# A change to a kernel

A Trainium2 kernel in raw Bass. Each change is traced through the code before it is run; then its result is given, and at the end why.

## The inputs

From the reference program:

~~~python
kernel_name = 'mk_gnn_resnorm_d1_gnn_r8_8cd8c2'
_drawn_inputs = setup_inputs
def setup_inputs(seed: int=0):
    np.random.seed(seed)
    _w = jnp.asarray
    def _rec_inputs():
        import jax
        import jax.numpy as jnp
        _gk = jax.random.key(seed)
        x = -0.000202 + 1 * jax.random.normal(jax.random.fold_in(_gk, 1), (6250, 128), jnp.float32)
        _s = jax.random.randint(jax.random.fold_in(_gk, 2), (100000,), 0, 6250, jnp.int32)
        _d = jax.random.randint(jax.random.fold_in(_gk, 3), (100000,), 0, 6250, jnp.int32)
        _loop = jnp.arange(6250, dtype=jnp.int32)
        src = jnp.concatenate([_s, _d, _loop])
        dst = jnp.concatenate([_d, _s, _loop])
        _o = jnp.argsort(dst, stable=True)
        src = src[_o]
        dst = dst[_o]
        edge_attr_128 = -6.47781e-05 + 0.999943 * jax.random.normal(jax.random.fold_in(_gk, 11), (206250, 128), jnp.float32)
        return (x, src, dst, edge_attr_128)
    x, src, dst, edge_attr_128 = _rec_inputs()
    def _L0_gnn_setup():
        import jax, jax.numpy as jnp
        import numpy as np
        N_NODES = 6250
        N_EDGES = 200000
        F = 128
        UNITS = 128
        def leaky_relu2(x):
            return jnp.where(x > 0, x, 0.2 * x)
        def glorot(key, shape):
            lim = np.sqrt(6.0 / (shape[0] + shape[1]))
            return jax.random.uniform(key, shape, jnp.float32, -lim, lim)
        key = jax.random.key(seed)
        ks = jax.random.split(key, 8)
        node = jax.random.normal(ks[0], (N_NODES, F), jnp.float32)
        edge = jax.random.normal(ks[1], (N_EDGES, F), jnp.float32)
        edge_index = jax.random.randint(ks[2], (N_EDGES, 2), 0, N_NODES, jnp.int64)
        W_lin = glorot(ks[3], (F, UNITS))
        b_lin = jnp.zeros((UNITS,), jnp.float32)
        W_att = glorot(ks[4], (2 * F, UNITS))
        b_att = jnp.zeros((UNITS,), jnp.float32)
        w_alpha = glorot(ks[5], (UNITS, 1))
        return {'node': node, 'edge': edge, 'edge_index': edge_index, 'W_lin': W_lin, 'b_lin': b_lin, 'W_att': W_att, 'b_att': b_att, 'w_alpha': w_alpha}
    _L0_gnn_all = _L0_gnn_setup()
    _L0_gnn_in = {k: v for k, v in _L0_gnn_all.items() if k in ('W_lin', 'b_lin', 'W_att', 'b_att', 'w_alpha')}
    del _L0_gnn_all
    return {'x': x, 'src': src, 'dst': dst, 'edge_attr_128': edge_attr_128, 'L0_gnn_W_lin': _L0_gnn_in['W_lin'], 'L0_gnn_b_lin': _L0_gnn_in['b_lin'], 'L0_gnn_W_att': _L0_gnn_in['W_att'], 'L0_gnn_b_att': _L0_gnn_in['b_att'], 'L0_gnn_w_alpha': _L0_gnn_in['w_alpha']}
def setup_inputs(seed=0):
    import zlib
    import numpy as np
    out = dict(_drawn_inputs(seed))
    spreads = {'L0_gnn_b_lin': (0.0, 0.1), 'L0_gnn_b_att': (0.0, 0.8)}
    factors = {}
    for name, (base, spread) in spreads.items():
        noise = np.random.default_rng([zlib.crc32(name.encode()), seed]).standard_normal(out[name].shape)
        drawn = base * np.exp(spread * noise) if base else spread * noise
        out[name] = jnp.asarray(drawn.astype(out[name].dtype))
    for name, factor in factors.items():
        out[name] = (out[name] * factor).astype(out[name].dtype)
    return out
~~~

## The kernel

This version passes the check below. Parts that the changes do not touch are left out, as marked.

~~~python
from contextlib import ExitStack
import concourse.bass as bass
from concourse import mybir
F32 = mybir.dt.float32
BF16 = mybir.dt.bfloat16
I32 = mybir.dt.int32
ALU = mybir.AluOpType
ACT = mybir.ActivationFunctionType
AX_X = mybir.AxisListType.X
P = 128
BIG = float(2.0 ** 100)
LOW = float(2.0 ** 90)
EPS = 1e-5
SLOPE = 0.2
def gnn_kernel(nc, x, src, dst, w_lin, b_lin, w_att, b_att, w_alpha, out):
    N, F = x.shape
    E = src.shape[0]
    NB = -(-N // P)
    TAIL = N - (NB - 1) * P
    C = 4
    CHUNK = C * P
    PER = 4
    UNIT = P
    U = 8
    R = 2 * F + 1
    ONES = 2 * F
    W = 512
# ... lines 28 to 34 stand in the diff
    PC = PROWS * W // P
    PAD_ROW = NB * P
    SENDER_BITS = 13
    BLOCK_BITS = SENDER_BITS + UNIT_BITS
    MARK = 1 << 30
# ... lines 40 to 46 stand in the diff
    FULL_ROWS = P - LEFT_ROWS
    FROM = [0] + [W * P + n * FULL_ROWS * W for n in range(OPEN)]
    E_L = E - FROM[OPEN]
    ROWS_L, REST_L = E_L // W, E_L % W
    LEFT_AT = [None] + [FULL_ROWS] * (OPEN - 1) + [ROWS_L + 1]
    PADS_FROM = LEFT_AT[OPEN] + LEFT_ROWS
    NL = -(-((E_L + LEFT * UNIT + PAD_PLACES) // UNIT) // PER)
    NCHS = [NO] * OPEN + [NL]
    BEGIN = [NO * s for s in range(SETS)]
# ... lines 56 to 79 stand in the diff
    ROWS_EACH = 8
    ROW_CHUNKS = -(-UNIT // ROWS_EACH)
    RING_S = 2
    COUNTS_S = 4
# ... lines 84 to 91 stand in the diff
    run_ends = [None] + [run_ends_of(s) for s in range(1, SETS)]
    SORT_FROM, SORTED_AT = [None, 1], [None]
# ... lines 94 to 112 stand in the diff
    TOTALS_AT = SORT_FROM[OPEN] + PREPARING + COUNTING + 1
    RAW_AT, LAST_AT, COUNT_AT = 12, 20, 23
    entry_at = {BEGIN[s] + 2: s for s in range(OPEN)}
# ... lines 116 to 118 left out
    GROUP = KEPT // GROUPS
# ... lines 120 to 125 left out
    come = [0] * NCH
    for k in range(NCH):
        come[k] = (come[k - U] if k >= U else 0) + 16 * len(units_by_pool[k])
# ... lines 129 to 138 stand in the diff
        if k in boundary_at:
            for kind in ("group", "lows", "old"):
                s = boundary_at[k]
# ... lines 142 to 150 stand in the diff
    sorted_dram = [nc.dram_tensor(f"windows{s}", [WINDOWS, UNIT], F32, kind="Internal").ap() for s in range(OPEN)]
    lanes_dram = [nc.dram_tensor(f"lane_list{s}", [P * W], BF16, kind="Internal").ap() for s in range(SETS)]
    with ExitStack() as ctx:
        def sb(name, shape, dt):
            return ctx.enter_context(nc.sbuf_tensor(name, shape, dt))
        def psum(name, shape, dt):
            return ctx.enter_context(nc.psum_tensor(name, shape, dt))
        def sem(name):
            return ctx.enter_context(nc.semaphore(name))
        identf = sb("identf", [P, P], F32)
        identb = sb("identb", [P, P], BF16)
# ... lines 162 to 168 stand in the diff
        bit_i = sb("bit_i", [P, 1], I32)
# ... lines 170 to 180 left out
        single_at = sb("single_at", [P, 2, UNIT], I32)
        single_rows = sb("single_rows", [P, RING_S, R], F32)
        keys_i = sb("keys", [P, 2, W], I32)
        keys = keys_i[:].bitcast(F32)
        rows_of = sb("rows_of", [P, W], F32)
# ... lines 186 to 189 left out
        senders = sb("senders", [P, 2, W], I32)
        blocks = sb("blocks", [P, KEPT], I32)
# ... lines 192 to 206 stand in the diff
        is_last = sb("is_last", [P, GROUPS], F32)
# ... lines 208 to 214 left out
        counting = sb("counting", [P, W], BF16)
# ... lines 216 to 222 stand in the diff
        block_i = sb("block_i", [P, NB + 1], I32)
        block_f = sb("block_f", [P, NB + 1], F32)
# ... lines 225 to 241 left out
        packed = sb("packed", [1, NCH], I32)
        lanes_all = sb("lanes_all", [P, LANE_RING, CHUNK], BF16)
# ... lines 244 to 250 stand in the diff
        sloped = sb("sloped", [P, 2, CHUNK], F32)
# ... lines 252 to 264 left out
        turned_ps = psum("turned_ps", [P, 4 * CHUNK], F32)
        aside = turned_ps[:, 0:CHUNK]
        weights_ps = turned_ps[:, CHUNK:2 * CHUNK]
# ... lines 268 to 273 left out
        columns_i = columns[:].bitcast(I32)
        senders_of = senders[:].rearrange("q s (c n) -> q s n c", n=P)
# ... lines 276 to 278 left out
        filled = sem("filled")
        emptied = sem("emptied")
        consts = sem("consts")
        consts_v = sem("consts_v")
# ... lines 283 to 292 left out
        counted = sem("counted")
# ... lines 294 to 299 left out
        compared = [sem(f"compared{s}") for s in range(SETS)]
        run_done = [sem(f"run_done{s}") for s in range(SETS)]
        turned = sem("turned")
        turn_out = sem("turn_out")
# ... lines 304 to 309 stand in the diff
        firsts_in = [sem(f"firsts_in{s}") for s in range(OPEN)]
        lanes_made = sem("lanes_made")
        lanes_ready = sem("lanes_ready")
        lanes_stored = [sem(f"lanes_stored{s}") for s in range(SETS)]
        lanes_in = [sem(f"lanes_in{r}") for r in range(LANE_RING)]
        unpacked = sem("unpacked")
        blocks_ready = sem("blocks_ready")
# ... lines 317 to 329 left out
        qv_stored = [sem("qv_stored0"), sem("qv_stored1")]
# ... lines 331 to 337 stand in the diff
        gathered = [sem(f"gathered{r}") for r in range(U)]
# ... lines 339 to 351 left out
        high_sums_done = sem("high_sums_done")
# ... lines 353 to 363 left out
        stored = sem("stored")
# ... lines 365 to 371 stand in the diff
        LAST_V = 4
        assert BATCHES[-1][1] * BY == NB
# ... lines 374 to 389 left out
        def place(k):
            s = min(k // NO, OPEN)
            return s, k - BEGIN[s]
        block = ctx.enter_context(nc.Block())
        @block.sync
        def _(sp):
# ... lines 396 to 474 left out
            def fetch_rows(k):
# ... lines 476 to 478 left out
                s, row = place(single_of[n])
                first = k % ROW_CHUNKS * ROWS_EACH
                if first == 0:
# ... lines 482 to 493 stand in the diff
            for k in range(NCH):
# ... lines 495 to 510 left out
        def _(pool):
            g = nc.gpsimd
            g.iota(block_i[:], pattern=[[1, NB + 1]], base=0, channel_multiplier=0).then_inc(consts, 1)
# ... lines 514 to 525 stand in the diff
            pool.wait_ge(bias_split, 1)
            for at in (low, high):
                g.tensor_tensor(bias_f[at, :], bias_f[at, :], bias_parts[at, :], ALU.subtract).then_inc(bias_split, 1)
# ... lines 529 to 541 left out
            def scatter(s):
# ... lines 543 to 545 left out
                for c in range(PER):
# ... lines 547 to 549 left out
                    ).then_inc(scattered, 16)
            scatter(0)
            pool.wait_ge(qv_stored[0], 16 * (PAIRS - PAIRS // 2))
# ... lines 553 to 566 stand in the diff
                    scatter(scatter_at[k])
                gather(k)
        @block.scalar
        def _(act):
# ... lines 571 to 602 left out
                copy_part(g, 2)
# ... lines 604 to 625 stand in the diff
                act.wait_ge(aside_ps, aside_no[name])
                a.activation(out, ps, ACT.Copy, **more).then_inc(aside_out, 1)
# ... lines 628 to 651 stand in the diff
                    act.wait_ge(leaky_ready, k - 1)
                a.activation(sloped[:, k % 2, :], hidden_ps[:, k % 2, :], ACT.Copy, scale=SLOPE).then_inc(sloped_ready, 1)
# ... lines 654 to 668 left out
            def copy_weights(k):
                act.wait_ge(weights_done, k + 1)
# ... lines 671 to 678 stand in the diff
                slope(k)
# ... lines 680 to 686 stand in the diff
                if k + 4 < NCH:
                    slope(k + 4)
                if k + 1 < NCH:
# ... lines 690 to 707 stand in the diff
                    aside_copy(("totals", OPEN), sign_sums[:], aside[:, 0:NB + 1])
                if k in absent_at:
                    aside_copy(("absent", absent_at[k]), absent[:], aside[0:NB, 0:1], scale=-1.0, bias=1.0)
# ... lines 711 to 742 left out
                                 bias=offset[:, b:b + 1]).then_inc(normed_a, 1)
# ... lines 744 to 750 stand in the diff
            pe.wait_ge(x_in, 32)
# ... lines 752 to 768 left out
            def lessen_p(g, part):
                pe.wait_ge(part_ready, 3 * g + part + 1)
                if part == 0:
                    pe.wait_ge(qv_ready, g + 1)
                for n in range(min(2, NB - 2 * g)):
                    at = (2 * g + n) * F
                    mm = t.matmul(pair_ps[g % 2][:, n, 0:F], minusb[:], p_parts[part][:, at:at + F], start=False,
# ... lines 776 to 792 stand in the diff
                        pe.wait_ge(turn_out, 2 * run + h - 1)
                    for at in range(0, PIECE, P):
                        mm = t.transpose(turned_ps[:, h * CHUNK + at:h * CHUNK + at + P],
                                         keys[:, ends_in[run], h * PIECE + at:h * PIECE + at + P], identf[:])
                    mm.then_inc(turned, 1)
                for g in TABLE_BEHIND.get(run, []):
                    table_pair(g)
            def aside_free(name):
# ... lines 801 to 816 stand in the diff
                for c in range(C):
# ... lines 818 to 824 stand in the diff
            def hidden(k, of):
# ... lines 826 to 894 left out
            def besides(k):
                if k in turn_at:
# ... lines 897 to 901 left out
                    for c in range(C):
                        mm = t.transpose(aside[:, c * P:(c + 1) * P], keys[:, ends_in[run], c * P:(c + 1) * P], identf[:])
# ... lines 904 to 915 stand in the diff
                    s = absent_at[k]
# ... lines 917 to 943 left out
        def _(dve):
            v = nc.vector
            v.memset(bias_f[:], 0.0).then_inc(filled, 1)
            v.memset(x_sb[:, NB - 1, :], 0.0).then_inc(filled, 1)
            v.memset(identf[:], 0.0).then_inc(filled, 1)
# ... lines 949 to 955 stand in the diff
            v.memset(qv_out[:, :, :, ONES:R], 1.0).then_inc(filled, 1)
            v.memset(peaks[:, 0:1], 0.5 * BIG).then_inc(filled, 1)
            dve.wait_ge(consts, 4)
            v.tensor_copy(part_f[:], part_i[:]).then_inc(consts_v, 1)
            v.tensor_copy(window_no[:], window_i[:]).then_inc(consts_v, 1)
            v.tensor_scalar(thresholds[:], block_i[:], -1.0, 0.5, ALU.mult, ALU.add).then_inc(consts_v, 1)
            v.tensor_scalar(bit_i[:], part_i[:], 1, None, ALU.bitwise_and).then_inc(consts_v, 1)
            v.tensor_copy(block_f[:], block_i[:]).then_inc(consts_v, 1)
# ... lines 964 to 970 stand in the diff
            v.tensor_scalar(pad_up[:], pad_col[:], -2.0, float(W - 1), ALU.mult, ALU.add).then_inc(pad_steps, 1)
            v.tensor_scalar(pad_turn[:], pad_row_bit[:], -1.0, 1.0, ALU.mult, ALU.add).then_inc(pad_steps, 1)
            v.tensor_scalar(pad_sign[:], pad_row_bit[:], 2.0, -1.0, ALU.mult, ALU.add).then_inc(pad_steps, 1)
# ... lines 974 to 1006 left out
            def compare_mirrored(src, dst, half):
                ins, outs = [x.rearrange("p (m t d) -> p m t d", t=2, d=half) for x in (src, dst)]
                a, b = ins[:, :, 0, :], ins[:, :, 1, ::-1]
# ... lines 1010 to 1038 stand in the diff
                if s < OPEN:
                    dve.wait_ge(kept_in[s], 16)
                    v.tensor_scalar(bits[0:NO, :], kept_i[0:NO, :], SENDER_BITS, P - 1, ALU.arith_shift_right,
                                    ALU.bitwise_and).then_inc(lanes_made, 1)
# ... lines 1043 to 1051 left out
                else:
# ... lines 1053 to 1057 left out
                    v.tensor_scalar(lane_rows[:], kept_i[:], float(PAD_ROW), float(P), ALU.is_ge, ALU.mult).then_inc(lanes_made, 1)
                    dve.wait_ge(lanes_made, s + 3)
                    v.tensor_tensor(lane_rows[:], lane_rows[:], bits[:], ALU.add).then_inc(lanes_ready, 1)
                    dve.wait_ge(*fetched_in(max(n for k, n in single_no.items() if place(k)[0] == s - 2)))
# ... lines 1062 to 1086 stand in the diff
                for n in (2, 1, 0):
# ... lines 1088 to 1132 left out
            def count_left():
                dve.wait_ge(counts_in, 16)
                v.tensor_scalar(left[:], left[:], BLOCK_BITS, 63, ALU.arith_shift_right, ALU.bitwise_and).then_inc(counted, 1)
# ... lines 1136 to 1150 stand in the diff
                    yield
            def padding():
                dve.wait_ge(aside_out, aside_no["totals", OPEN])
# ... lines 1154 to 1185 left out
            def sort_in_loop(s):
# ... lines 1187 to 1202 left out
                for n, (phase, stage) in enumerate(stages):
# ... lines 1204 to 1206 left out
                    step_of(keys[sorting, now, :], keys[sorting, 1 - now, :], 1 << stage).then_inc(compared[s], 1)
                    done, now = done + 1, 1 - now
                    if n % 2:
# ... lines 1210 to 1223 stand in the diff
                        if run == 0 and n == 0:
                            last = compare_mirrored(src, dst, PIECE)
                        elif run % 2 == 0:
                            last = compare(src, dst, W >> (n + 1))
                        elif n >= phase - LOCAL:
                            last = compare(src, dst, W >> (n - (phase - LOCAL) + 1))
                        else:
                            last = compare(src, dst, 1 << (phase - LOCAL - 1 - n))
                        now = 1 - now
                        if n < stages - 1:
                            last.then_inc(compared[s], 1)
# ... lines 1235 to 1241 stand in the diff
            pack_keys(0, slice(0, P))
            dve.wait_ge(consts_v, 6)
# ... lines 1244 to 1253 left out
            def within(now, done, mirrored=False):
# ... lines 1255 to 1259 left out
                for n in range(small + LEAD):
                    for h, stage in ((0, n), (1, n - LEAD)):
                        if 0 <= stage < small:
# ... lines 1263 to 1268 left out
                            if not end:
                                done += 1
# ... lines 1271 to 1277 stand in the diff
                if run % 2:
                    stages = phase - LOCAL
                    for h in (0, 1):
                        side = [keys[:, n, h * PIECE:(h + 1) * PIECE] for n in (now, 1 - now)]
                        dve.wait_ge(turn_out, 2 * (run - 1) + h + 1)
                        for n in range(stages):
                            if n:
                                dve.wait_ge(compared[0], done)
                            end = n == stages - 1
                            compare(side[n % 2], side[1 - n % 2], 1 << (stages - 1 - n)).then_inc(
# ... lines 1288 to 1295 stand in the diff
                                dve.wait_ge(compared[0], done)
                            end = stage == UNIT_BITS
                            compare(keys[:, now, :], keys[:, 1 - now, :], 1 << stage).then_inc(
                                run_done[0] if end else compared[0], 1)
                            now, done = 1 - now, done if end else done + 1
# ... lines 1301 to 1309 stand in the diff
            dve.wait_ge(blk_packed, 4)
# ... lines 1311 to 1369 left out
            def besides(k):
                nonlocal sorting_now, steps
                for s in range(1, SETS):
                    if k == SORT_FROM[s]:
                        sorting_now, steps = sort_in_loop(s), 0
                    if SORT_FROM[s] <= k <= SORTED_AT[s]:
                        next(sorting_now)
                        steps += 1
# ... lines 1378 to 1384 stand in the diff
                    find_senders(senders_at[k])
# ... lines 1386 to 1475 left out
~~~

## The check

Each version is built for the chip and then run in the instruction-level simulator with its race detector on. The run must end, and the outputs must be finite and agree with the reference within bounds. A version can fail by a data race, a semaphore race, a deadlock, NaN or inf, wrong values, a read of memory that it has not written, or a refusal by the build. The simulator fills memory that was never written with NaN and refuses most reads of bytes that still belong to an earlier tile.

## Change 1, to the kernel above

~~~diff
--- before.py
+++ after.py
@@ -28,7 +28,6 @@
     PIECE = W // 2
     LOCAL = W.bit_length() - 1
     PHASES = LOCAL + P.bit_length() - 1
-    RUNS = 2 * (PHASES - LOCAL)
     UNIT_BITS = UNIT.bit_length() - 1
     PAD_PLACES = NB * (UNIT - 1)
     PROWS = -(-PAD_PLACES // W)
@@ -40,7 +39,8 @@
     OPEN = 3
     SETS = OPEN + 1
     WINDOWS = W * P // UNIT
-    LEFT = NB - 1
+    HALVES = 2
+    LEFT = HALVES * (NB - 1)
     KEPT = WINDOWS - LEFT
     NO = KEPT // PER
     LEFT_ROWS = LEFT * UNIT // W
@@ -56,24 +56,29 @@
     NCH = sum(NCHS)
     EACH_LEFT = LEFT * UNIT // P
     assert F == P and KEPT == NO * PER and LEFT * UNIT == LEFT_ROWS * W and NO <= P and NB <= 50
-    assert 0 < REST_L and PADS_FROM % 2 == 1 and PADS_FROM < 64 < PADS_FROM + PROWS <= P
+    assert 0 < REST_L and PADS_FROM % 2 == 1 and 64 < PADS_FROM < 96 and PADS_FROM + PROWS <= P
     assert PAD_ROW % P == 0 and PAD_ROW + P <= 1 << SENDER_BITS and W == CHUNK
+    def phases_of(s):
+        return PHASES if s == OPEN else PHASES - HALVES.bit_length() + 1
+    def runs_of(s):
+        return 2 * (phases_of(s) - LOCAL)
     def phase_of(run):
         return LOCAL + (run + 1) // 2
-    def stages_of(run):
+    def stages_of(s, run):
         stages = LOCAL if run % 2 == 0 else (run + 1) // 2
-        if run == RUNS - 1:
+        if run == runs_of(s) - 1:
             stages += LOCAL - UNIT_BITS
         return stages
     starts_in, ends_in, now = [], [], 0
-    for run in range(RUNS):
+    for run in range(runs_of(OPEN)):
         starts_in.append(now)
-        now = (now + (LOCAL * (LOCAL + 1) // 2 if run == 0 else stages_of(run))) % 2
+        now = (now + (LOCAL * (LOCAL + 1) // 2 if run == 0 else stages_of(OPEN, run))) % 2
         ends_in.append(now)
         now = 1 - now
-    PAD_AT, SORTED = ends_in[0], ends_in[-1]
+    PAD_AT = ends_in[0]
+    SORTED = [(starts_in[runs_of(s) - 1] + stages_of(s, runs_of(s) - 1)) % 2 for s in range(SETS)]
     PREPARING = 3
-    COUNTING = 6
+    COUNTING = 11
     PADDING = 10
     GAP = 1
     LANE_RING = 4
@@ -84,8 +89,8 @@
     def run_ends_of(s):
         step = PREPARING + LOCAL * (LOCAL - 1) // 4 + (COUNTING + PADDING if s == OPEN else 0)
         ends = []
-        for run in range(RUNS):
-            step += -(-stages_of(run) // 2)
+        for run in range(runs_of(s)):
+            step += -(-stages_of(s, run) // 2)
             ends.append(step - 1)
             step += GAP
         return ends
@@ -94,19 +99,19 @@
     for s in range(1, SETS):
         SORTED_AT.append(SORT_FROM[s] + run_ends[s][-1])
         SORT_FROM.append(SORTED_AT[s] + 14)
-    turn_at = {SORT_FROM[s] + run_ends[s][run] + 1: (s, run) for s in range(1, SETS) for run in range(RUNS - 1)}
+    turn_at = {SORT_FROM[s] + run_ends[s][run] + 1: (s, run) for s in range(1, SETS) for run in range(runs_of(s) - 1)}
     rows_at = {SORTED_AT[s] + 1: s for s in range(1, SETS)}
     windows_at = {SORTED_AT[s] + 2: s for s in range(1, OPEN)}
-    before_at = {SORTED_AT[s] + 3: s for s in range(1, OPEN)}
-    places_at = {SORTED_AT[s] + 4: s for s in range(1, OPEN)}
+    order_at = {SORTED_AT[s] + 3: s for s in range(1, OPEN)}
+    places_at = {SORTED_AT[s] + 4 + n: (s, n) for s in range(1, OPEN) for n in (0, 1)}
     edges_at = {SORTED_AT[s] + 12: s + 1 for s in range(1, OPEN)}
-    scatter_at = {SORTED_AT[s] + 13: s for s in range(1, OPEN)}
-    read_at = {SORTED_AT[s] + 17: s for s in range(1, OPEN)}
+    scatter_at = {SORTED_AT[s] + 14: s for s in range(1, OPEN)}
+    read_at = {SORTED_AT[s] + 18: s for s in range(1, OPEN)}
     left_at = {SORT_FROM[s] + 6: s for s in range(1, SETS)}
-    cols_at = {SORTED_AT[s] + 13: s for s in range(1, OPEN)}
-    lanes_at = {SORTED_AT[s] + (12 if s < OPEN else 3): s for s in range(1, SETS)}
-    store_at = {SORTED_AT[s] + (20 if s < OPEN else 11): s for s in range(1, SETS)}
-    senders_at = {SORTED_AT[s] + (15 if s < OPEN else 4): s for s in range(1, SETS)}
+    cols_at = {SORTED_AT[s] + 14: s for s in range(1, OPEN)}
+    lanes_at = {SORTED_AT[s] + (13 if s < OPEN else 3): s for s in range(1, SETS)}
+    store_at = {SORTED_AT[s] + (21 if s < OPEN else 11): s for s in range(1, SETS)}
+    senders_at = {SORTED_AT[s] + (16 if s < OPEN else 4): s for s in range(1, SETS)}
     blocks_at = {at + 1: s for at, s in senders_at.items()}
     EMPTY_AT = SORTED_AT[OPEN - 1] + 3
     PADS_AT = SORT_FROM[OPEN] + PREPARING + COUNTING + LOCAL * (LOCAL - 1) // 4 + PADDING - 1
@@ -129,10 +134,10 @@
     assert all(at + U + 2 < BEGIN[s] for at, s in senders_at.items())
     assert all(at < BEGIN[s + 1] - 4 for at, s in group_at.items() for s in [s[0]])
     aside_no = {}
-    for name in (("rows", 0), ("before", 0), ("cols", 0)):
+    for name in (("rows", 0), ("order", 0), ("cols", 0)):
         aside_no[name] = len(aside_no) + 1
     for k in range(NCH):
-        for kind, at in (("turn", turn_at), ("rows", rows_at), ("before", before_at), ("cols", cols_at),
+        for kind, at in (("turn", turn_at), ("rows", rows_at), ("order", order_at), ("cols", cols_at),
                          ("totals", {TOTALS_AT: OPEN}), ("absent", absent_at), ("group", group_at)):
             if k in at:
                 aside_no[(kind, at[k])] = len(aside_no) + 1
@@ -142,9 +147,9 @@
                 aside_no[(kind, (s, GROUPS - 1) if kind == "group" else s)] = len(aside_no) + 1
     QUADS = -(-NB // 4)
     PAIRS = -(-NB // 2)
-    TABLE_BEFORE = [0, 1, 2, 3, 4, 5, 6, 7]
-    TABLE_BEHIND = {1: [8, 9], 3: [10, 11], 5: [12, 13], 6: [14], 7: [15, 16], 8: [17], 9: [18, 19], 10: [20], 11: [21, 22], 12: [23]}
-    TABLE_LAST = [24]
+    TABLE_BEFORE = [0, 1, 2, 3, 4, 5, 6]
+    TABLE_BEHIND = {1: [7, 8], 3: [9, 10], 5: [11, 12], 6: [13], 7: [14, 15], 8: [16], 9: [17, 18], 10: [19, 20]}
+    TABLE_LAST = [21, 22, 23, 24]
     table = nc.dram_tensor("qv_table", [(NB + 1) * P, R], F32, kind="Internal").ap()
     flat_table = table.rearrange("n r -> (n r)")
     pads_dram = nc.dram_tensor("pads", [P, PC], F32, kind="Internal").ap()
@@ -162,7 +167,6 @@
         minusb = sb("minusb", [P, P], BF16)
         onesb = sb("onesb", [P, P], BF16)
         other = sb("other", [P, P], BF16)
-        earlier = sb("earlier", [P, P], F32)
         part_f = sb("part_f", [P, 1], F32)
         onesf = sb("onesf", [P, P], F32)
         part_i = sb("part_i", [P, 1], I32)
@@ -192,15 +196,14 @@
         limits = sb("limits", [P, 2, PER], F32)
         limit_blocks = sb("limit_blocks", [P, 2, PER], I32)
         mixed_up = sb("mixed_up", [P, PER], F32)
-        mixed_sum = sb("mixed_sum", [P, PER], F32)
-        mixed_before = sb("mixed_before", [P, PER], F32)
-        mixed_place = sb("mixed_place", [P, PER], F32)
-        before = sb("before", [P, 1], F32)
-        unmoved = sb("unmoved", [P, PER], F32)
+        rank_block = sb("rank_block", [P, PER], F32)
+        rank = sb("rank", [P, PER], F32)
+        ranks = sb("ranks", [P, PER * P], F32)
+        lower = sb("lower", [P, PER * P], BF16)
+        place_f = sb("place_f", [P, PER], F32)
         place_i = sb("place_i", [P, PER], I32)
         window_i = sb("window_i", [P, PER], I32)
         window_no = sb("window_no", [P, PER], F32)
-        window_up = sb("window_up", [P, PER], F32)
         firsts = sb("firsts", [P, 2, GROUPS], I32)
         first_blocks = sb("first_blocks", [P, 2, GROUPS], I32)
         first_f = sb("first_f", [P, GROUPS], F32)
@@ -216,7 +219,7 @@
         signs = sb("signs", [P, NB + 1], F32)
         left = sb("left", [P, EACH_LEFT], I32)
         left_f = sb("left_f", [P, EACH_LEFT], F32)
-        reached = sb("reached", [P, 10, EACH_LEFT], F32)
+        reached = sb("reached", [P, 5, EACH_LEFT], F32)
         left_counts = sb("left_counts", [P, 50], F32)
         all_signs = sb("all_signs", [P, NB + 1], F32)
         thresholds = sb("thresholds", [P, NB + 1], F32)
@@ -244,7 +247,6 @@
         fresh = sb("fresh", [P, NCH * 2 * PER], BF16)
         peaks = sb("peaks", [P, 2 + 2 * KEPT], F32)
         lows = sb("lows", [P, 2 * KEPT], F32)
-        index = sb("index", [P, U, C], I32)
         rows = sb("rows", [P, U, C, R], F32)
         onehotT = sb("onehotT", [P, 4, CHUNK], BF16)
         leaky = sb("leaky", [P, 2, CHUNK], F32)
@@ -304,6 +306,7 @@
         aside_ps = sem("aside_ps")
         aside_out = sem("aside_out")
         windowed = sem("windowed")
+        ranked = sem("ranked")
         placed = sem("placed")
         scattered = sem("scattered")
         kept_in = [sem(f"kept_in{s}") for s in range(OPEN)]
@@ -331,7 +334,6 @@
         pad_rows_ready = sem("pad_rows_ready")
         pad_rows_stored = sem("pad_rows_stored")
         w_cols_ready = sem("w_cols_ready")
-        indexed = sem("indexed")
         single_found = sem("single_found")
         single_ready = sem("single_ready")
         fetched = [sem(f"fetched{n}") for n in range(COUNTS_S)]
@@ -365,7 +367,7 @@
         SLICES = 7
         BY = NB // SLICES
         LEAD = 2
-        FILLS = 12
+        FILLS = 11
         X_STEP = 4
         assert SLICES * BY == NB
         BATCHES = [(0, 3), (3, 5), (5, 6), (6, 7)]
@@ -482,12 +484,12 @@
                     sp.wait_ge(single_ready, s + 1)
                     if n >= RING_S:
                         sp.wait_ge(high_sums_done, single_of[n - RING_S] + 1)
-                for r in range(first, min(first + ROWS_EACH, UNIT), 4):
+                for r in range(first, min(first + ROWS_EACH, UNIT), 8):
                     starts = nc.values_load_multi_w_load_instructions(
-                        single_at[row:row + 1, s % 2, r:r + 4], engines=(mybir.EngineType.SP,), min_val=0,
+                        single_at[row:row + 1, s % 2, r:r + 8], engines=(mybir.EngineType.SP,), min_val=0,
                         max_val=(PAD_ROW + P - 1) * R,
                         skip_runtime_bounds_check_because="they are rows of the table, times the length of a row")[1]
-                    for i in range(4):
+                    for i in range(8):
                         sp.dma_start(single_rows[r + i:r + i + 1, n % RING_S, :],
                                      flat_table[bass.ds(starts[i], R)].rearrange("(a r) -> a r", a=1)
                                      ).then_inc(fetched_in(n)[0], 16)
@@ -514,12 +516,10 @@
             g.iota(part_i[:], pattern=[[0, 1]], base=0, channel_multiplier=1).then_inc(consts, 1)
             g.iota(pad_i[:], pattern=[[1, PC]], base=0, channel_multiplier=PC).then_inc(consts, 1)
             g.iota(window_i[:], pattern=[[1, PER]], base=0, channel_multiplier=PER).then_inc(consts, 1)
-            pool.wait_ge(filled, 7)
+            pool.wait_ge(filled, 6)
             for t, one in ((identf, 1.0), (identb, 1.0), (minusb, -1.0), (other, 0.0)):
                 g.affine_select(out=t[:], in_=t[:], compare_op=ALU.not_equal, fill=one, base=0,
                                 pattern=[[-1, P]], channel_multiplier=1).then_inc(consts, 1)
-            g.affine_select(out=earlier[:], in_=earlier[:], compare_op=ALU.is_gt, fill=0.0, base=0,
-                            pattern=[[1, P]], channel_multiplier=-1).then_inc(consts, 1)
             pool.wait_ge(weights_in, 11 * 16)
             low, high = slice(32, 64), slice(64, 96)
             g.tensor_copy(bias_parts[:], bias_f[:]).then_inc(bias_split, 1)
@@ -553,14 +553,16 @@
             pool.wait_ge(qv_stored[1], 16 * (PAIRS // 2))
             pool.wait_ge(pad_rows_stored, 16)
             def gather(k):
-                pool.wait_ge(indexed, k + 1)
+                s, n = place(k)
+                if n == 0:
+                    pool.wait_ge(unpacked, s + 1)
                 if k >= U:
                     pool.wait_ge(high_sums_done, k - U + 1)
                 pool.nop(nofuse=True)
                 for c in units_by_pool[k]:
                     g.indirect_dma_start(
                         out=rows[:, k % U, c, :], out_offset=None, in_=table,
-                        in_offset=bass.IndirectOffsetOnAxis(ap=index[:, k % U, c:c + 1], axis=0),
+                        in_offset=bass.IndirectOffsetOnAxis(ap=senders[:, s % 2, c * P + n:c * P + n + 1], axis=0),
                     ).then_inc(gathered[k % U], 16)
             for k in range(NCH):
                 if k in scatter_at:
@@ -604,22 +606,22 @@
             copy_xT(0)
             for g in TABLE_BEFORE:
                 table_pair(g)
-            def piece_out(run, from_ps, to_keys):
+            def piece_out(s, run, from_ps, to_keys):
                 phase = phase_of(run)
                 if run % 2:
                     return a.activation(to_keys, from_ps, ACT.Identity)
-                last = phase + 1 == PHASES
+                last = phase + 1 == phases_of(s)
                 turn = dict(t=2 if last else 4, q=1 << (phase - LOCAL))
                 ins = from_ps.rearrange("p (g t q) -> p g t q", **turn)
                 outs = to_keys.rearrange("p (g t q) -> p g t q", **turn)
                 same, other_way = (slice(0, 1), slice(1, 2)) if last else (slice(0, 4, 3), slice(1, 3))
                 a.activation(outs[:, :, same, :], ins[:, :, same, :], ACT.Identity)
                 return a.activation(outs[:, :, other_way, :], ins[:, :, other_way, :], ACT.Identity, scale=-1.0)
-            for run in range(RUNS - 1):
+            for run in range(runs_of(0) - 1):
                 for h in (0, 1):
                     act.wait_ge(turned, 2 * run + h + 1)
                     at = slice(h * PIECE, (h + 1) * PIECE)
-                    piece_out(run, turned_ps[:, h * CHUNK:h * CHUNK + PIECE], keys[:, 1 - ends_in[run], at]).then_inc(turn_out, 1)
+                    piece_out(0, run, turned_ps[:, h * CHUNK:h * CHUNK + PIECE], keys[:, 1 - ends_in[run], at]).then_inc(turn_out, 1)
                 for g in TABLE_BEHIND.get(run, []):
                     table_pair(g)
             def aside_copy(name, out, ps, **more):
@@ -628,24 +630,16 @@
             def rows_out(s):
                 if s:
                     act.wait_ge(scattered, 64 * min(s, OPEN))
-                aside_copy(("rows", s), rows_of[:], aside)
-            def before_out(s):
-                aside_copy(("before", s), before[:], aside[:, 0:1])
+                    aside_copy(("rows", s), rows_of[:], aside)
+                else:
+                    act.wait_ge(turned, 2 * (runs_of(0) - 1) + 1)
+                    a.activation(rows_of[:], weights_ps, ACT.Copy).then_inc(aside_out, 1)
             def columns_out(s):
                 aside_copy(("cols", s), columns[:].rearrange("p (c n) -> p c n", n=P)[:, :, 0:NO],
                            aside.rearrange("p (c n) -> p c n", n=P)[:, :, 0:NO])
             rows_out(0)
-            before_out(0)
             for g in TABLE_LAST:
                 table_pair(g)
-            columns_out(0)
-            def stage_index(k):
-                s, n = place(k)
-                if k >= U:
-                    act.wait_ge(gathered[k % U], come[k - U])
-                if n == 0:
-                    act.wait_ge(unpacked, s + 1)
-                a.activation(index[:, k % U, :], senders_of[:, s % 2, n, :], ACT.Copy).then_inc(indexed, 1)
             def slope(k):
                 act.wait_ge(hidden_done, k + 1)
                 if k >= 2:
@@ -671,8 +665,6 @@
                 if k >= 2:
                     act.wait_ge(high_sums_done, k - 1)
                 a.activation(weights[:, k % 2, :], weights_ps, ACT.Copy).then_inc(weights_ready, 1)
-            for k in range(U):
-                stage_index(k)
             for k in range(4):
                 if k >= 2:
                     weigh(k - 2)
@@ -680,7 +672,6 @@
                 if k >= 2:
                     lessen(k - 2)
             copy_weights(0)
-            stage_index(U)
             def step(k):
                 if k + 2 < NCH:
                     weigh(k + 2)
@@ -690,18 +681,14 @@
                     copy_weights(k + 1)
                 if k + 2 < NCH:
                     lessen(k + 2)
-                if k + U + 1 < NCH:
-                    stage_index(k + U + 1)
                 besides(k)
             def besides(k):
                 if k in turn_at:
                     s, run = turn_at[k]
                     act.wait_ge(aside_ps, aside_no["turn", (s, run)])
-                    piece_out(run, aside, keys[:, 1 - ends_in[run], :]).then_inc(aside_out, 1)
+                    piece_out(s, run, aside, keys[:, 1 - ends_in[run], :]).then_inc(aside_out, 1)
                 if k in rows_at:
                     rows_out(rows_at[k])
-                if k in before_at:
-                    before_out(before_at[k])
                 if k in cols_at:
                     columns_out(cols_at[k])
                 if k == TOTALS_AT:
@@ -744,7 +731,7 @@
         @block.tensor
         def _(pe):
             t = nc.tensor
-            pe.wait_ge(consts, 9)
+            pe.wait_ge(consts, 8)
             pe.wait_ge(filled, FILLS)
             pe.wait_ge(weights_in, 11 * 16)
             pe.wait_ge(bias_split, 7)
@@ -776,17 +763,17 @@
                                   stop=(part == 1), skip_group_check=True)
                 mm.then_inc(p_less, 1)
             def table_pair(g):
+                lessen_p(g, 0)
                 if g % 2 == 0 and g // 2 + 1 < QUADS:
                     turn_x(g // 2 + 1)
                 if g + 1 < PAIRS:
                     project(g + 1)
-                lessen_p(g, 0)
                 lessen_p(g, 1)
             turn_x(0)
             project(0)
             for g in TABLE_BEFORE:
                 table_pair(g)
-            for run in range(RUNS - 1):
+            for run in range(runs_of(0) - 1):
                 for h in (0, 1):
                     pe.wait_ge(run_done[0], 2 * run + h + 1)
                     if run:
@@ -801,16 +788,20 @@
                 pe.wait_ge(aside_out, aside_no[name] - 1)
             def turn_rows(s):
                 if s == 0:
-                    pe.wait_ge(turn_out, 2 * (RUNS - 1))
-                pe.wait_ge(run_done[s], 2 * RUNS + 1 if s == 0 else RUNS)
+                    pe.wait_ge(turn_out, 2 * (runs_of(s) - 1))
+                pe.wait_ge(run_done[s], 2 * runs_of(s) + 1 if s == 0 else runs_of(s))
                 aside_free(("rows", s))
                 for c in range(C):
-                    mm = t.transpose(aside[:, c * P:(c + 1) * P], keys[:, SORTED, c * P:(c + 1) * P], identf[:])
+                    mm = t.transpose(aside[:, c * P:(c + 1) * P], keys[:, SORTED[s], c * P:(c + 1) * P], identf[:])
                 mm.then_inc(aside_ps, 1)
-            def count_before(s):
-                pe.wait_ge(windowed, 8 * s + 5)
-                aside_free(("before", s))
-                t.matmul(aside[:, 0:1], earlier[:], mixed_sum[:, PER - 1:PER], start=True, stop=True).then_inc(aside_ps, 1)
+                if s == 0:
+                    for c in range(C):
+                        mm = t.transpose(weights_ps[:, c * P:(c + 1) * P], keys[:, SORTED[s], c * P:(c + 1) * P], identf[:])
+                    mm.then_inc(turned, 1)
+            def spread_ranks(s):
+                pe.wait_ge(windowed, 7 * s + 7)
+                aside_free(("order", s))
+                t.matmul(aside, onesf[:], ranks[:], start=True, stop=True).then_inc(aside_ps, 1)
             def turn_kept(s):
                 pe.wait_ge(kept_in[s], 16)
                 aside_free(("cols", s))
@@ -818,7 +809,7 @@
                     mm = t.transpose(aside[:, c * P:c * P + NO], kept[0:NO, c * P:(c + 1) * P], identf[0:NO, 0:NO])
                 mm.then_inc(aside_ps, 1)
             turn_rows(0)
-            count_before(0)
+            spread_ranks(0)
             for g in TABLE_LAST:
                 table_pair(g)
             turn_kept(0)
@@ -904,12 +895,12 @@
                     mm.then_inc(aside_ps, 1)
                 if k in rows_at:
                     turn_rows(rows_at[k])
-                if k in before_at:
-                    count_before(before_at[k])
+                if k in order_at:
+                    spread_ranks(order_at[k])
                 if k in cols_at:
                     turn_kept(cols_at[k])
                 if k == TOTALS_AT:
-                    pe.wait_ge(counted, 2 + 2 * 5 + 1)
+                    pe.wait_ge(counted, 2 + 2 * 10 + 1)
                     aside_free(("totals", OPEN))
                     t.matmul(aside[:, 0:NB + 1], onesf[:], all_signs[:], start=True, stop=True).then_inc(aside_ps, 1)
                 if k in absent_at:
@@ -949,7 +940,6 @@
             v.memset(identb[:], 0.0).then_inc(filled, 1)
             v.memset(minusb[:], 0.0).then_inc(filled, 1)
             v.memset(other[:], -BIG).then_inc(filled, 1)
-            v.memset(earlier[:], 1.0).then_inc(filled, 1)
             v.memset(onesf[:], 1.0).then_inc(filled, 1)
             v.memset(onesb[:], 1.0).then_inc(filled, 1)
             v.memset(pad_rows[:], 0.0).then_inc(filled, 1)
@@ -964,7 +954,6 @@
             v.memset(signs[:, 0:1], float(W)).then_inc(signed, 1)
             dve.wait_ge(consts_v, 4)
             v.tensor_scalar(row_sign[:], bit_i[:], -2.0, 1.0, ALU.mult, ALU.add).then_inc(consts_v, 1)
-            v.tensor_scalar(window_up[:], window_no[:], -1.0, float(WINDOWS - 1), ALU.mult, ALU.add).then_inc(consts_v, 1)
             v.tensor_scalar(pad_row_bit[:], pad_i[:], LOCAL, 1, ALU.arith_shift_right, ALU.bitwise_and).then_inc(pad_steps, 1)
             v.tensor_scalar(pad_col[:], pad_i[:], W - 1, None, ALU.bitwise_and).then_inc(pad_steps, 1)
             dve.wait_ge(pad_steps, 2)
@@ -1010,29 +999,37 @@
                 v.tensor_tensor(outs[:, :, 0, :], a, b, ALU.min)
                 return v.tensor_tensor(outs[:, :, 1, :], a, b, ALU.max)
             def find_windows(s):
-                n = 8 * s
-                dve.wait_ge(aside_out, aside_no["rows", s])
-                windows = rows_of[:].rearrange("p (c e) -> p c e", c=PER)
+                n = 7 * s
+                dve.wait_ge(aside_ps if s == 0 else aside_out, aside_no["rows", s])
+                windows = (aside if s == 0 else rows_of[:]).rearrange("p (c e) -> p c e", c=PER)
                 v.tensor_reduce(limits[:, 0, :], windows, AX_X, ALU.max).then_inc(windowed, 1)
                 v.tensor_reduce(limits[:, 1, :], windows, AX_X, ALU.min).then_inc(windowed, 1)
                 dve.wait_ge(windowed, n + 2)
-                v.tensor_scalar(limit_blocks[:], limits[:].bitcast(I32), BLOCK_BITS, None, ALU.arith_shift_right).then_inc(windowed, 1)
+                v.tensor_scalar(limit_blocks[:], limits[:].bitcast(I32), BLOCK_BITS, 63, ALU.arith_shift_right,
+                                ALU.bitwise_and).then_inc(windowed, 1)
                 dve.wait_ge(windowed, n + 3)
                 v.tensor_tensor(mixed_up[:], limit_blocks[:, 0, :], limit_blocks[:, 1, :], ALU.not_equal).then_inc(windowed, 1)
                 dve.wait_ge(windowed, n + 4)
-                v.tensor_tensor_scan(mixed_sum[:], mixed_up[:], mixed_up[:], 0.0, ALU.add, ALU.max).then_inc(windowed, 1)
+                v.scalar_tensor_tensor(out=rank_block[:], in0=mixed_up[:], scalar=64.0, in1=limit_blocks[:, 0, :],
+                                       op0=ALU.mult, op1=ALU.max).then_inc(windowed, 1)
                 dve.wait_ge(windowed, n + 5)
-                v.tensor_tensor(mixed_before[:], mixed_sum[:], mixed_up[:], ALU.subtract).then_inc(windowed, 1)
-                v.tensor_tensor(unmoved[:], mixed_up[:], window_up[:], ALU.mult).then_inc(windowed, 1)
-            def find_places(s):
-                dve.wait_ge(aside_out, aside_no["before", s])
-                dve.wait_ge(windowed, 8 * s + 7)
-                v.scalar_tensor_tensor(out=mixed_place[:], in0=mixed_before[:], scalar=before[:], in1=window_no[:],
-                                       op0=ALU.add, op1=ALU.subtract).then_inc(windowed, 1)
-                dve.wait_ge(windowed, 8 * s + 8)
-                if s:
-                    dve.wait_ge(scattered, 64 * s)
-                v.tensor_tensor(place_i[:], unmoved[:], mixed_place[:], ALU.subtract).then_inc(placed, 1)
+                v.scalar_tensor_tensor(out=rank[:], in0=rank_block[:], scalar=float(WINDOWS), in1=window_no[:],
+                                       op0=ALU.mult, op1=ALU.add).then_inc(windowed, 1)
+                dve.wait_ge(windowed, n + 6)
+                v.tensor_tensor(ranks[:].rearrange("p (c n) -> p c n", c=PER), identf[:].unsqueeze(1).to_broadcast([P, PER, P]),
+                                rank[:].unsqueeze(2).to_broadcast([P, PER, P]), ALU.mult).then_inc(windowed, 1)
+            def find_places(s, half):
+                dve.wait_ge(aside_ps, aside_no["order", s])
+                for c in (0, 1) if half == 0 else (2, 3):
+                    last = v.tensor_scalar(lower[:], aside, rank[:, c:c + 1], None, ALU.is_lt, ALU.add,
+                                           accum_out=place_f[:, c:c + 1])
+                    last.then_inc(aside_out if c == PER - 1 else ranked, 1)
+                if half:
+                    dve.wait_ge(ranked, 3 * (s + 1))
+                    dve.wait_ge(aside_out, aside_no["order", s])
+                    if s:
+                        dve.wait_ge(scattered, 64 * s)
+                    v.tensor_copy(place_i[:], place_f[:]).then_inc(placed, 1)
             def find_lanes(s):
                 if s:
                     dve.wait_ge(lanes_stored[s - 1], 16)
@@ -1062,25 +1059,27 @@
                     v.tensor_scalar(single_at[:, s % 2, :], kept_i[:, (PER - 1) * UNIT:PER * UNIT], float(R), None,
                                     ALU.mult).then_inc(single_ready, 1)
             def columns_of(s):
-                whole = columns_i if s < OPEN else keys_i[:, SORTED, :]
+                whole = aside.bitcast(I32) if s == 0 else columns_i if s < OPEN else keys_i[:, SORTED[s], :]
                 return whole.rearrange("p (c n) -> p n c", n=P)[:, 0:NCHS[s], :]
             def find_senders(s):
-                if s < OPEN:
+                if s == 0:
+                    dve.wait_ge(aside_ps, aside_no["cols", s])
+                elif s < OPEN:
                     dve.wait_ge(aside_out, aside_no["cols", s])
                 else:
-                    dve.wait_ge(run_done[s], RUNS)
+                    dve.wait_ge(run_done[s], runs_of(s))
                 if s >= 2:
-                    dve.wait_ge(indexed, BEGIN[s - 1])
+                    dve.wait_ge(high_sums_done, BEGIN[s - 1])
                 v.tensor_scalar(senders_of[:, s % 2, 0:NCHS[s], :], columns_of(s), (1 << SENDER_BITS) - 1, None,
                                 ALU.bitwise_and).then_inc(unpacked, 1)
             def find_blocks(s):
                 units = NCHS[s] * PER
                 v.tensor_scalar(blocks[:, 0:units].rearrange("p (n c) -> p n c", c=PER), columns_of(s), BLOCK_BITS, 63,
-                                ALU.arith_shift_right, ALU.bitwise_and).then_inc(blocks_ready, 1)
-                dve.wait_ge(blocks_ready, s + 1)
+                                ALU.arith_shift_right, ALU.bitwise_and).then_inc(blocks_ready if s else aside_out, 1)
+                dve.wait_ge(*((blocks_ready, s) if s else (aside_out, aside_no["cols", 0])))
                 if s == OPEN:
                     v.tensor_scalar(blocks[:, 0:units], blocks[:, 0:units], float(NB - 1), None, ALU.min).then_inc(blocks_ready, 1)
-                    dve.wait_ge(blocks_ready, s + 2)
+                    dve.wait_ge(blocks_ready, s + 1)
                 four = blocks[0:1, 0:units].rearrange("a (w n) -> a n w", n=4)
                 words = packed[:, BEGIN[s]:BEGIN[s] + NCHS[s]]
                 v.tensor_copy(words, four[:, 3, :]).then_inc(blk_packed, 1)
@@ -1136,15 +1135,15 @@
                 dve.wait_ge(counted, 1)
                 v.tensor_copy(left_f[:], left[:]).then_inc(counted, 1)
                 yield
-                for q in range(5):
+                for q in range(10):
                     dve.wait_ge(counted, 2 + 2 * q)
-                    v.tensor_tensor(reached[:], left_f[:].unsqueeze(1).to_broadcast([P, 10, EACH_LEFT]),
-                                    block_f[:, 10 * q:10 * q + 10].unsqueeze(2).to_broadcast([P, 10, EACH_LEFT]),
+                    v.tensor_tensor(reached[:], left_f[:].unsqueeze(1).to_broadcast([P, 5, EACH_LEFT]),
+                                    block_f[:, 5 * q:5 * q + 5].unsqueeze(2).to_broadcast([P, 5, EACH_LEFT]),
                                     ALU.is_ge).then_inc(counted, 1)
                     dve.wait_ge(counted, 3 + 2 * q)
-                    v.tensor_reduce(left_counts[:, 10 * q:10 * q + 10], reached[:], AX_X, ALU.add).then_inc(counted, 1)
-                    if q == 4:
-                        dve.wait_ge(counted, 12)
+                    v.tensor_reduce(left_counts[:, 5 * q:5 * q + 5], reached[:], AX_X, ALU.add).then_inc(counted, 1)
+                    if q == 9:
+                        dve.wait_ge(counted, 22)
                         dve.wait_ge(signed, NB + 1)
                         v.scalar_tensor_tensor(out=all_signs[:], in0=left_counts[:], scalar=2.0, in1=signs[:],
                                                op0=ALU.mult, op1=ALU.add).then_inc(counted, 1)
@@ -1210,14 +1209,14 @@
                         yield
                 if s == OPEN:
                     yield from padding()
-                for run in range(RUNS):
+                for run in range(runs_of(s)):
                     if run:
                         for gap in range(GAP):
                             yield
                         now = starts_in[run]
                         dve.wait_ge(aside_out, aside_no["turn", (s, run - 1)])
                         sorting = slice(0, P)
-                    stages, phase = stages_of(run), phase_of(run)
+                    stages, phase = stages_of(s, run), phase_of(run)
                     for n in range(stages):
                         dve.wait_ge(compared[s], done)
                         src, dst = keys[sorting, now, :], keys[sorting, 1 - now, :]
@@ -1235,7 +1234,7 @@
                             done += 1
                         else:
                             last.then_inc(run_done[s], 1)
-                            assert steps == run_ends[s][run] and now == ends_in[run]
+                            assert steps == run_ends[s][run] and now == (SORTED[s] if run == runs_of(s) - 1 else ends_in[run])
                         if n % 2 or n == stages - 1:
                             yield
             dve.wait_ge(edges_in[0], 32)
@@ -1271,7 +1270,7 @@
                                 left_to[h] = done
                 return done
             done = within(now, done, mirrored=True)
-            for run in range(1, RUNS):
+            for run in range(1, runs_of(0)):
                 phase, now = phase_of(run), starts_in[run]
                 if run == 3:
                     make_pad_rows()
@@ -1288,8 +1287,8 @@
                                 run_done[0] if end else compared[0], 1)
                             if not end:
                                 done += 1
-                    if run == RUNS - 1:
-                        dve.wait_ge(run_done[0], 2 * RUNS)
+                    if run == runs_of(0) - 1:
+                        dve.wait_ge(run_done[0], 2 * runs_of(0))
                         now = (now + stages) % 2
                         for stage in range(LOCAL - 1, UNIT_BITS - 1, -1):
                             if stage < LOCAL - 1:
@@ -1301,9 +1300,10 @@
                 else:
                     dve.wait_ge(turn_out, 2 * run)
                     done = within(now, done)
-            assert now == SORTED
+            assert now == SORTED[0]
             find_windows(0)
-            find_places(0)
+            find_places(0, 0)
+            find_places(0, 1)
             find_lanes(0)
             find_senders(0)
             find_blocks(0)
@@ -1378,7 +1378,7 @@
                 if k in windows_at:
                     find_windows(windows_at[k])
                 if k in places_at:
-                    find_places(places_at[k])
+                    find_places(*places_at[k])
                 if k in lanes_at:
                     find_lanes(lanes_at[k])
                 if k in senders_at:
~~~

### Trace

1. Hunks in order.
- Constants: `HALVES = 2`, `LEFT`, `phases_of`, `runs_of`, `stages_of(s, run)`, `SORTED` per set, `COUNTING = 11`.
- Schedules: `order_at`, `places_at` in halves; scatter, read, cols, lanes, store and senders one step later.
- `aside_no`: "order" replaces "before". Table pairs are redistributed.
- Buffers: `earlier`, `index`, `mixed_sum`, `mixed_before`, `mixed_place`, `before`, `unmoved`, `window_up` go; `rank*`, `ranks`, `lower`, `place_f` come. Semaphore `indexed` goes, `ranked` comes.
- SP: 8 registers per load.
- Pool: `filled` 6, one `affine_select` fewer, gathers index by `senders`.
- ACT: `piece_out(s, ...)`, `rows_out(0)` from `weights_ps`, no `stage_index`, no `columns_out(0)`.
- PE: `consts` 8, `lessen_p(g, 0)` moved first, `turn_rows(0)` written twice, `spread_ranks`.
- DVE: `find_windows`, `find_places`, `find_senders`, `find_blocks`, `count_left`, sort loops.

2. Constants. N=6250 gives NB=49. LEFT=96, KEPT=512-96=416, NO=104, LEFT_ROWS=24, FULL_ROWS=104. FROM=[0, 65536, 118784, 172032], E_L=34218, ROWS_L=66, REST_L=426. PADS_FROM=67+24=91, odd and between 64 and 96. PAD_PLACES=6223, PROWS=13, 91+13=104 <= 128. NL=ceil((52729//128)/4)=103, so NCH=415. The printed asserts hold. The padding body and GROUPS are left out.

3. Is the shortened sort right? LOCAL=9, PHASES=16. `phases_of(0)`=16-2+1=15, `runs_of(0)`=12; for OPEN 14. Run 10 has phase 14, so `last` holds with q=32, t=2: odd groups of 32 rows are negated back, making every sign positive. Run 11 does 6 row stages, merging 64 rows, plus 2 column stages. This leaves two ascending halves of 256 windows. Each has at most 48 mixed windows, so 96 in all, exactly LEFT.

4. Parity. `SORTED[s] = (starts_in[11] + 8) % 2`. DVE for set 0: `now=(now+6)%2`, then two toggles; the sum is the same. Earlier runs use `stages_of(OPEN, run)`, equal to the open sets' value for runs 0 to 10. The asserts agree.

5. Ranks. Block `& 63` is at most 48; mixed gives `max(64, block)`=64. rank = block*512+window, at most 64*512+511=33279, exact in fp32. The ones matmul over a diagonal gives each rank on all partitions. `is_lt` with an add counts lower ranks, a permutation of 0..511; mixed windows come last. Pure windows fill at least 416 places, in block order. The scatter destinations are unique.

6. `windowed`: 2 reductions, then blocks, mixed, rank_block, rank, ranks: 7 per set. PE waits `7 * s + 7`: 7, 14, 21. `ranked`: c=0,1,2 give 3 per set, and the wait is `3 * (s + 1)`; c=3 goes to `aside_out`, also waited for before `place_i`. `lower` is overwritten by successive DVE instructions and nobody reads it; they run in the DVE's strict FIFO.

7. New DVE read of `identf`. DVE itself waits only `consts` 4, and the select is the fifth increment. Before `find_windows(0)`, however, it waits on `turn_out` and `aside_ps`, which descend from PE's `pe.wait_ge(consts, 8)`. Consts are 4 iotas plus 4 selects = 8. Fills: 6 before the selects, then onesf, onesb, pad_rows, qv_out, peaks = 11. Both totals fit.

8. Can set 0's rows collide in PSUM? `aside` is bank 0 of `turned_ps`, `weights_ps` bank 1, each 512 fp32. DVE reads bank 0 after `aside_ps` 1; ACT reads bank 1 after `turned` 2*11+1=23, and the loop gives 22 before it. PE wrote both after `turn_out` 22. PE overwrites bank 0 only after `windowed` 7 and `aside_out` 1. The latter is also ACT's copy finishing, so the later PE writes of `weights_ps` are ordered too. The two readers use different banks, which the Trainium skill's PSUM page allows.

9. `aside_out` has two incrementing engines now. Value 1 is ACT, 2 is DVE (c=3), 3 is DVE `find_blocks(0)`. PE's `aside_free` serializes each use, so no two increments are pending together. `find_senders(0)` reads `aside` before `find_blocks(0)` on the same FIFO engine, so the latter's increment covers both. Their columns stop at 104, as `turn_kept` writes.

10. `blocks_ready` skips set 0: set 1 waits 1, set 2 waits 2, OPEN waits 3 then 4. Those match. Any waiter in omitted lines cannot be judged.

11. Gathers. Pool waits `unpacked, s + 1` at n=0 (k=0, 104, 208, 312), then reads `senders[:, s % 2, c*P+n]`, matching `senders_of`. Set 2 overwrites half 0 after `high_sums_done` 104, when every set 0 gather has been consumed; OPEN waits 208. The removed ACT wait on `gathered` protected only `index`.

12. Schedule. SORTED_AT: 75, 163, 283; SORT_FROM: 1, 89, 177. Senders at 91, 179, 287; plus 10 gives 101<104, 189<208, 297<312. Counting: 1+10 yields = 11; `counted` reaches 22, then 23, and PE waits 2+20+1=23. `reached` is 5*96, the old size, and 10*5=50 columns.

13. Does an `aside` user fall between order (+3) and half 1 (+5)? PE would then wait for a later DVE step. Printed kinds: cols +14, and next-set turns much later. `absent_at` and `group_at` are defined in omitted lines, so this stays unresolved; `EMPTY_AT`=166 equals `order_at` of set 2.

14. PE's table order: `lessen_p(g, 0)` now precedes `turn_x` and `project(g + 1)`. It needs `part_ready` 3g+1 and `qv_ready` g+1, which concern pair g, already projected. A cycle would need ACT to copy the next `xT` before part 0; ACT's body is omitted. The pairs 0-6, 7-20, 21-24 match on both engines, and keys of `TABLE_BEHIND` end at 10, the last looped run.

15. Space: `ranks` 2048 B, `lower` 1024 B and `left` and `left_f` 384 B are added. `earlier`, `index`, `blocks`, `peaks` and `lows` shrink or go by about 1600 B. Growth is small. SP holds 8 start registers per load.

16. Weighing: no printed line yields a fault. The riskiest new access is DVE reading `aside` directly for set 0, closed by `windowed` 7 and by the `aside_out` increments. Residual risk is a deadlock from the reordered table pair or from an `aside` user beside order. A pass is the forecast.

Verdict before the run: it passes the check (chance of passing: 73 in 100).

### Result

The version failed with a data race.

~~~text
RaceCondition: Single-core race (core 0)
WRITE(lower) without proper synchronization with prior op WRITE(lower) which is DVE instruction #407, but this WRITE is only synchronized with DVE instructions through #406.
Prior Instruction I-68175 : DVE TensorScalarPtr wait:S[aside_ps]>=2 out=[dt.bfloat16@lower_set:[[512, 128], [1, 512]], dt.float32@place_f_set:[[4, 128], [1, 1]]] in=[dt.float32@turned_ps_set:[[2048, 128], [1, 512]], dt.float32@rank_set:[[4, 128], [1, 1]]] op0=AluOpType.is_lt reverse0=False op1=AluOpType.add reverse1=False apply_transpose=False is_tensor_scalar_addr=False is_scalar_tensor_tensor=False is_tensor_tensor_scan=False negate_second_output=False  update:S[ranked]++1
Current Instruction I-68176 : DVE TensorScalarPtr out=[dt.bfloat16@lower_set:[[512, 128], [1, 512]], dt.float32@place_f_set+1:[[4, 128], [1, 1]]] in=[dt.float32@turned_ps_set:[[2048, 128], [1, 512]], dt.float32@rank_set+1:[[4, 128], [1, 1]]] op0=AluOpType.is_lt reverse0=False op1=AluOpType.add reverse1=False apply_transpose=False is_tensor_scalar_addr=False is_scalar_tensor_tensor=False is_tensor_tensor_scan=False negate_second_output=False  update:S[ranked]++1
~~~

## Trying a fix

DVE #407, I-68175, writes `lower` and column 0 of `place_f`, after waiting `aside_ps` 2. The current I-68176 is the c=1 pass of `find_places(0, 0)`: it writes all of `lower` again, has no wait, and is synchronized only through #406. Both increment `ranked`, but the change waits on `ranked` only after c=3. Step 6 saw the overwrite and relied on FIFO order, which the race detector does not accept between the two writes here. The loop over `lower` set it off. c=2 and c=3 repeat the slip, in every set. Each overwrite needs the previous completion: with three increments per set, column c has to wait for `3 * s + c`. At c=0 of a later set, the previous c=3 is already covered by the `aside_out` wait. Waits need no more SBUF, unlike four copies of `lower`.

~~~diff
--- before.py
+++ after.py
@@ -1022,4 +1022,6 @@
                 dve.wait_ge(aside_ps, aside_no["order", s])
                 for c in (0, 1) if half == 0 else (2, 3):
+                    if c:
+                        dve.wait_ge(ranked, 3 * s + c)
                     last = v.tensor_scalar(lower[:], aside, rank[:, c:c + 1], None, ALU.is_lt, ALU.add,
                                            accum_out=place_f[:, c:c + 1])
~~~

Set s enters with `ranked` at 3s; c=0, 1 and 2 raise it to 3s+1, 3s+2 and 3s+3, exactly what c=1, 2 and 3 wait for. All those increments come earlier on the DVE, so no wait can deadlock. No buffer or total changes. The message came in set 0, so faults in the main loop could still be hidden: left-out users of `aside`, the eight-register load, or a count tied to the new schedule. A pass is more likely than not. Chance of passing: 72 in 100.

The patched version passed the check.

The run confirms the waits: column c starts after `ranked` reaches `3 * s + c`. It was not run on a chip. The patch cures the fault and leaves the later wait at `3 * (s + 1)` redundant. More slots in `lower` are the other place. "in every set" is a guess for c=2 after set 0: left-out loop lines stand between the halves and may already order it.

## Why change 1 failed

The rule that decides the case comes from the message: two writes of the same bytes by the DVE need a wait or an explicit drain that covers the first, because program order alone does not count. Before the change no such pair stood here. `find_places` wrote `mixed_place` once per set, waited `windowed` at `8 * s + 8`, and then wrote `place_i`.

On a chip the failing pair would likely do no harm (not run): no printed line reads `lower`, and the results that matter go to separate columns of `place_f`, whose readers do wait. Here only the checker objects.

The trace in hindsight. Step 6 met the place and closed it wrongly: "`lower` is overwritten by successive DVE instructions and nobody reads it; they run in the DVE's strict FIFO." It assumed that a dead output and queue order satisfy the race detector. The Trainium skill's VectorE page warns that the DRAIN does not make a same-engine read-after-write safe, so queue order alone does not stand in for a wait there; for two writes, the message makes the same demand.

The printed code showed the habit: `find_windows` waits on `windowed` between its dependent steps, and other DVE chains wait on `counted`, `compared` and `pad_steps`. The question asked was who reads `lower`, when the one that mattered was who writes it again.

Step 16's "no printed line yields a fault" falls with it. The patched version passed with every other hunk of the change in place, so the reordered table pair and the users of `aside` that steps 13, 14 and 16 left open brought no failure in the check.

To carry over. When a change makes instructions of the DVE write the same scratch bytes, in a loop or not, and even if nobody reads them, check that each later write comes after a wait or an explicit drain that covers the earlier one, directly or through other waits, or give each write its own slot, since this race detector did not accept the DVE's queue order.
